# A change to a kernel

A Trainium2 kernel in raw Bass. Each change is traced through the code before it is run; then its result is given, and at the end why.

## The inputs

From the reference program:

~~~python
kernel_name = 'mk_seq_preln_d1_jaxref_r8_a2981b'
_drawn_inputs = setup_inputs
def setup_inputs(seed: int=0):
    np.random.seed(seed)
    _w = jnp.asarray
    def _L0_attn_setup():
        import jax, jax.numpy as jnp
        import numpy as np
        D_K, D_MODEL, NUM_HEADS = (64, 128, 16)
        def _xavier(key, shape):
            fan_in, fan_out = (shape[-2], shape[-1])
            limit = float(np.sqrt(6.0 / (fan_in + fan_out)))
            return jax.random.uniform(key, shape, jnp.float32, -limit, limit)
        key = jax.random.key(seed)
        kx, kq, kk, kv, ko = jax.random.split(key, 5)
        x = jax.random.normal(kx, (2, 256, D_MODEL), dtype=jnp.float32)
        w_q = _xavier(kq, (NUM_HEADS, D_MODEL, D_K))
        w_k = _xavier(kk, (NUM_HEADS, D_MODEL, D_K))
        w_v = _xavier(kv, (NUM_HEADS, D_MODEL, D_K))
        w_o = _xavier(ko, (NUM_HEADS * D_K, D_MODEL))
        return {'x': x, 'w_q': w_q, 'w_k': w_k, 'w_v': w_v, 'w_o': w_o}
    _L0_attn_in = _L0_attn_setup()
    def _L0_ffn_setup():
        import math
        import jax, jax.numpy as jnp
        import numpy as np
        B, S, D, F, E = (8, 256, 128, 512, 8)
        CAPACITY_FACTOR = 1.0
        key = jax.random.key(seed)
        k1, k2, k3, k4 = jax.random.split(key, 4)
        x = jax.random.normal(k1, (B, S, D), dtype=jnp.float32)
        Wr = jax.random.normal(k2, (D, E), dtype=jnp.float32) * (1.0 / math.sqrt(D))
        W1 = jax.random.normal(k3, (E, D, F), dtype=jnp.float32) * (1.0 / math.sqrt(D))
        W2 = jax.random.normal(k4, (E, F, D), dtype=jnp.float32) * (1.0 / math.sqrt(F))
        return {'x': x, 'Wr': Wr, 'W1': W1, 'W2': W2}
    _L0_ffn_in = _L0_ffn_setup()
    _d = {'L0_attn_x': _L0_attn_in['x'], 'L0_attn_w_q': _L0_attn_in['w_q'], 'L0_attn_w_k': _L0_attn_in['w_k'], 'L0_attn_w_v': _L0_attn_in['w_v'], 'L0_attn_w_o': _L0_attn_in['w_o'], 'L0_ffn_Wr': _L0_ffn_in['Wr'], 'L0_ffn_W1': _L0_ffn_in['W1'], 'L0_ffn_W2': _L0_ffn_in['W2']}
    _x0 = _d['L0_attn_x']
    _d['L0_attn_x'] = jax.random.normal(jax.random.fold_in(jax.random.key(seed), 1), (4, 1024, 128), dtype=_x0.dtype)
    del _x0
    return _d
def setup_inputs(seed=0):
    import zlib
    import numpy as np
    out = dict(_drawn_inputs(seed))
    spreads = {}
    factors = {}
    for name, (base, spread) in spreads.items():
        noise = np.random.default_rng([zlib.crc32(name.encode()), seed]).standard_normal(out[name].shape)
        drawn = base * np.exp(spread * noise) if base else spread * noise
        out[name] = jnp.asarray(drawn.astype(out[name].dtype))
    for name, factor in factors.items():
        out[name] = (out[name] * factor).astype(out[name].dtype)
    return out
~~~

## The kernel

This version passes the check below. Parts that the changes do not touch are left out, as marked.

~~~python
from contextlib import ExitStack
import concourse.bass as bass
from concourse import mybir
F32 = mybir.dt.float32
F32R = mybir.dt.float32r
I32 = mybir.dt.int32
U32 = mybir.dt.uint32
BF16 = mybir.dt.bfloat16
ALU = mybir.AluOpType
ACT = mybir.ActivationFunctionType
AX_X = mybir.AxisListType.X
P = 128
HALF = 512
EPS = 1e-5
QK_AT = {0: 0, 1: 1, 4: 2, 6: 3}
V_AT = {8: 0, 9: 1}
C_AT = {17: 0, 25: 1}
SUM_AT = {24: 0, 28: 1}
RECIP_AT = {25: (0, 0), 26: (0, 1), 27: (0, 2), 28: (0, 3), 29: (1, 0), 30: (1, 1), 31: (1, 2), 32: (1, 3)}
WO_AT = {14: 0, 19: 1}
MAX_FROM, MAX_TO = 4, 25
UNITS = 32
LOW_Q, LOW_K = 1, 2
Z_AT = {3: 0, 4: 1}
STATS_AT = 1
NORM_AT = 10
TURN_AT = {11: 0, 12: 1}
SUM_COPY_AT = {15: 0, 16: 1}
LOGITS_AT = 20
SHARE_AT = 22
RANKS_AT = 23
EARLY_TURN_AT = [{11: (1, 0), 12: (1, 1), 20: (2, 0), 21: (2, 1)}, {11: (3, 0), 12: (3, 1)}]
RESIDUAL_AFTER = 4
def max_units(u):
    def before(v):
        return UNITS * min(max(v - MAX_FROM, 0), MAX_TO - MAX_FROM) // (MAX_TO - MAX_FROM)
    return range(before(u), before(u + 1))
def block_kernel(nc, x_in, w_q, w_k, w_v, w_o, w_r, w_1, w_2, out):
    B, S, D = x_in.shape
    H, _, DK = w_q.shape
    E, _, F = w_1.shape
    T = B * S
    TT = T // P
    QT = S // P
    KT = S // P
    PAIRS = B * H // 2
    HP = H // 2
    CAP = -(-T // E)
    FC = F // P
    ST = CAP // P
    SCALE = 1.0 / float(DK) ** 0.5
    NB = 8
    KB = DK + NB
    RING = 4
# ... lines 55 to 62 left out
    W = 2 * D + 2
    slots_d = nc.dram_tensor("tokens_by_slot", (E * CAP, W), F32, kind="Internal").ap()
    out_rows = out.rearrange("b s d -> (b s) d")
    with ExitStack() as ctx:
        def sb(name, shape, dt=F32):
            return ctx.enter_context(nc.sbuf_tensor(name, shape, dt))
        def sem(name):
            return ctx.enter_context(nc.semaphore(name))
# ... lines 71 to 78 left out
        rows = sb("rows", [P, QT, W])
# ... lines 80 to 85 left out
        seen = sb("seen", [P, B + 1, E])
        cols = sb("routing_columns", [P, 6, TT])
        scatter_at = sb("scatter_at", [P, TT], I32)
        with ExitStack() as later:
            def sb_later(name, shape):
                return later.enter_context(nc.sbuf_tensor(name, shape, F32))
# ... lines 92 to 96 left out
        kA = [[sb(f"kA{i}{p}", [P, S], F32R) for p in range(2)] for i in range(2)]
        qA = [[sb(f"qA{i}{p}", [P, S], F32R) for p in range(2)] for i in range(2)]
        kB = [[sb(f"kB{i}{p}", [KB, S], F32R) for p in range(2)] for i in range(2)]
        qB = [[sb(f"qB{i}{p}", [KB, S], F32R) for p in range(2)] for i in range(2)]
# ... lines 101 to 104 left out
        V = [sb(f"V{i}", [P, KT * P]) for i in range(2)]
# ... lines 106 to 108 left out
        rc = sb("rc", [P, S])
        mxp = [sb(f"mxp{p}", [P, QT, 2]) for p in range(2)]
        mxw = [sb(f"mxw{p}", [P, KB]) for p in range(2)]
        rowmask = sb("rowmask", [KB, S])
        ones = sb("ones", [P, DK])
        XE = min(E, RING * 2 * S // (ST * W))
        def xe(e):
            at = (e % XE) * ST * W
            return ring[:, at:at + ST * W].rearrange("p (n w) -> p n w", w=W)
        def P_tile(kt, p, half):
            at = ((kt % RING) * 2 + p) * S + half * HALF
            return ring[:, at:at + HALF]
        ps_s = [ctx.enter_context(nc.psum_tensor(f"ps_s{i}", [P, HALF], F32)) for i in range(2)]
        ps_m = [ctx.enter_context(nc.psum_tensor(f"ps_m{i}", [P, HALF], F32)) for i in range(2)]
        ps_z = [ctx.enter_context(nc.psum_tensor(f"ps_z{i}", [P, HALF], F32)) for i in range(2)]
        ps_x = [ctx.enter_context(nc.psum_tensor(f"ps_x{i}", [P, HALF], F32)) for i in range(2)]
# ... lines 125 to 134 left out
        h_ready = sem("h_ready")
        residual_ready = sem("residual_ready")
        h_turned = sem("h_turned")
        hT_ready = sem("hT_ready")
        qk_done = sem("qk_done")
        qk_cast = sem("qk_cast")
        qk_copied = [sem(f"qk_copied{p}") for p in range(2)]
        qk_low = sem("qk_low")
        v_done = sem("v_done")
        v_copied = sem("v_copied")
        m_done = sem("m_done")
        maxed = sem("maxed")
        mx_ready = sem("mx_ready")
        c_done = sem("c_done")
        c_placed = sem("c_placed")
        scores_ready = sem("scores_ready")
        exp_done = sem("exp_done")
        pv_done = sem("pv_done")
        summed = sem("summed")
# ... lines 154 to 184 left out
        def h_tok(b):
            return rows[:, :, (b % 2) * D:(b % 2 + 1) * D]
        block = ctx.enter_context(nc.Block())
        PAIR_LOOP = (PAIRS - 6) // 2
        LAST_BY_PE = 2
        ROUTE_FROM = PAIRS - 4
        assert 8 * (B - 1) + 2 <= ROUTE_FROM + B - 2 and PAIRS - 1 - ROUTE_FROM == B - 1
        @block.sync
        def _(sp):
            for b in range(B):
                sp.dma_start(x2[:, b * S:(b + 1) * S].rearrange("p (n d) -> p n d", d=D),
                             x_t[b]).then_inc(x_loaded[b], 16)
            sp.dma_start(wr[:, :], w_r).then_inc(wr_loaded, 16)
            def load_weights(j, par):
                hp, b = j % HP, j // HP
                view = wst[par][:, 0:4 * DK].rearrange("p (h t k) -> p h t k", h=2, t=2)
                sp.dma_start(view[:, :, 0, :], wq_d[:, bass.ds(2 * hp, 2), :]).then_inc(w_loaded[par], 16)
                sp.dma_start(view[:, :, 1, :], wk_d[:, bass.ds(2 * hp, 2), :]).then_inc(w_loaded[par], 16)
                sp.dma_start(wst[par][:, 4 * DK:6 * DK].rearrange("p (h k) -> p h k", h=2),
                             wv_d[:, bass.ds(2 * hp, 2), :]).then_inc(w_loaded[par], 16)
                if not (isinstance(j, int) and j == 0):
                    sp.wait_ge(hT_ready, 2 * b + 2)
                    sp.dma_start(hTs[par][:, :], hT[:, bass.ds(b * S, S)]).then_inc(w_loaded[par], 16)
            def load_wo(j, par):
                sp.dma_start(wo[par][:, :].rearrange("p (o d) -> p o d", o=1),
                             wo_d[:, bass.ds(j % HP, 1), :]).then_inc(wo_loaded[par], 16)
# ... lines 211 to 213 left out
            def copy_high(j, par):
                for use in range(4):
                    p, half = divmod(use, 2)
                    c = slice(half * HALF, (half + 1) * HALF)
                    sp.wait_ge(qk_cast, 4 * j + use + 1)
                    sp.dma_start(qA[par][p][DK:P, c].bitcast(F32), qA[par][p][0:DK, c].bitcast(F32)).then_inc(qk_copied[p], 16)
                    sp.dma_start(kB[par][p][0:DK, c].bitcast(F32), kA[par][p][DK:P, c].bitcast(F32)).then_inc(qk_copied[p], 16)
            def transfers(j, par):
                copy_high(j, par)
                if not (isinstance(j, int) and j < 3):
                    sp.wait_ge(wo_done, 2 * j - 4)
                    load_wo(j - 1, 1 - par)
                if not (isinstance(j, int) and j == PAIRS - 1):
                    sp.wait_ge(v_done, 2 * j)
                    load_weights(j + 1, 1 - par)
            copy_high(0, 0)
            for j in range(1, 3):
                transfers(j, j % 2)
            sp.wait_ge(rows_cleared, 2)
            for n in range(E * CAP // S):
                sp.dma_start(slots_d[n * S:(n + 1) * S, :].rearrange("(p n) w -> p n w", p=P),
                             rows[:, :, :]).then_inc(slots_cleared, 16)
            with sp.Fori(0, PAIR_LOOP - 1) as i:
                for q in range(2):
                    transfers(2 * i + 3 + q, 1 - q)
            for j in range(2 * PAIR_LOOP + 1, PAIRS):
                transfers(j, j % 2)
            sp.wait_ge(wo_done, 2 * PAIRS - 4)
            load_wo(PAIRS - 1, (PAIRS - 1) % 2)
            sp.wait_ge(scores_ready, UNITS * PAIRS)
            sp.dma_start(w1_sb[:, :].rearrange("p (e f) -> p e f", e=E),
                         w_1.rearrange("e d f -> d e f")).then_inc(w1_loaded, 16)
# ... lines 246 to 262 left out
        def _(pool):
# ... lines 264 to 275 left out
            def then(ins):
                steps[0] += 1
                ins.then_inc(root_chain, 1)
                pool.wait_ge(root_chain, steps[0])
            def inverse_root(n):
                v, y, t = (roots[:, n, k, :] for k in range(3))
                pool.wait_ge(moments_ready, n + 1)
                then(pool.tensor_scalar(v, moments[:, n, :, 1], EPS, None, ALU.add))
                then(pool.tensor_scalar(y.bitcast(I32), v.bitcast(I32), -0.5, float(0x5F3759DF), ALU.mult, ALU.add))
                for step in range(4):
                    then(pool.tensor_tensor(t, y, y, ALU.mult))
                    then(pool.tensor_tensor(t, t, v, ALU.mult))
                    then(pool.tensor_scalar(t, t, -0.5, 1.5, ALU.mult, ALU.add))
                    if step < 3:
                        then(pool.tensor_tensor(y, y, t, ALU.mult))
                pool.tensor_tensor(y, y, t, ALU.mult).then_inc(root_ready, 1)
            def residual(b):
                pool.wait_ge(h_ready, b + 1)
                at = x2[:, b * S:(b + 1) * S].rearrange("p (t d) -> p t d", d=D)
                pool.tensor_tensor(at, at, h_tok(b), ALU.add).then_inc(residual_ready, 1)
            for b in range(2):
                inverse_root(b)
            for b in range(2):
                residual(b)
            def number_rows(b):
                if b == 0:
                    pool.wait_ge(slots_cleared, 16 * (E * CAP // S))
                else:
                    pool.wait_ge(scattered[b - 1], 16 * QT)
                pool.iota(rows[:, :, W - 1].bitcast(I32), pattern=[[P, QT]], base=b * S,
                          channel_multiplier=1).then_inc(row_numbers, 1)
            def scatter(b):
                pool.wait_ge(row_numbers, b + 1)
                pool.wait_ge(index_ready, b + 1)
                pool.wait_ge(sum_copied, 2 * b + 2)
                for t in range(QT):
                    i = b * QT + t
                    pool.indirect_dma_start(
                        out=slots_d, in_=rows[:, t, :], in_offset=None,
                        out_offset=bass.IndirectOffsetOnAxis(ap=scatter_at[:, i:i + 1].bitcast(U32), axis=0),
                        bounds_check=E * CAP - 1, oob_is_err=False).then_inc(scattered[b], 16)
            def add_up(j, par, early=None, routes=None, upto=KT):
                if routes is not None:
                    inverse_root(B + routes)
                    number_rows(routes)
                if early is not None:
                    inverse_root(early)
                for kt in range(1, upto):
                    if early is not None and kt == RESIDUAL_AFTER + 1:
                        residual(early)
                    if routes is not None and kt == KT - 1:
                        scatter(routes)
                    for p in range(2):
                        a = acc[par][:, p * S:(p + 1) * S]
                        n = 2 * (kt - 1) + p
                        pool.wait_ge(exp_done, UNITS * j + 4 * kt + 3 + p)
                        if kt > 1:
                            pool.wait_ge(summed, 14 * j + n - 1)
                        before = a if kt > 1 else ring[:, p * S:(p + 1) * S]
                        now = ring[:, ((kt % RING) * 2 + p) * S:((kt % RING) * 2 + p + 1) * S]
                        pool.tensor_tensor(a, before, now, ALU.add).then_inc(summed, 1)
            for j in range(2):
                add_up(j, j, early=2 + j)
            with pool.Fori(0, ROUTE_FROM // 2 - 1) as i:
                for par in range(2):
                    add_up(2 * i + 2 + par, par)
            for b in range(B - 1):
                add_up(ROUTE_FROM + b, b % 2, routes=b)
            add_up(PAIRS - 1, 1, upto=KT - LAST_BY_PE)
            inverse_root(2 * B - 1)
            number_rows(B - 1)
            scatter(B - 1)
            pool.wait_ge(residual_stored, 16 * B)
            for e in range(E):
                for n in range(ST):
                    pool.wait_ge(ye_ready, e * ST + n + 1)
                    pool.indirect_dma_start(
                        out=out_rows, in_=ye[e % 2][:, n * D:(n + 1) * D], in_offset=None,
                        out_offset=bass.IndirectOffsetOnAxis(ap=xe(e)[:, n, W - 1:W].bitcast(U32), axis=0),
                        bounds_check=T - 1, oob_is_err=False).then_inc(stored[e % 2], 16)
        @block.scalar
        def _(act):
            def copy_turned(n, into, done, turned):
                act.wait_ge(turned, n + 1)
                act.activation(into, ps_x[n % 2][:, :], ACT.Copy).then_inc(done, 1)
            def copy_hT(b, g):
                n = 2 * b + g
                copy_turned(n, hT[:, n * HALF:(n + 1) * HALF], hT_ready, h_turned)
            for g in range(2):
                copy_hT(0, g)
            def copy_h2T(b, g):
                if b > 0:
                    act.wait_ge(logits_done, b)
                copy_turned(2 * b + g, h2T[:, g * HALF:(g + 1) * HALF], h2T_ready, h2_turned)
            def copy_sums(b, g):
                act.wait_ge(h2_ready, b + 1)
                at = b * S + g * HALF
                act.activation(rows[:, g * QT // 2:(g + 1) * QT // 2, D:2 * D],
                               x2[:, at:at + HALF].rearrange("p (t d) -> p t d", d=D), ACT.Copy).then_inc(sum_copied, 1)
            def shares(b):
                act.wait_ge(shifted, b + 1)
                e = ex[:, b * QT:(b + 1) * QT, :]
                act.activation(e, e, ACT.Exp).then_inc(route_exp, 1)
            def cast_qk(j, par, use):
                p, half = divmod(use, 2)
                c = slice(half * HALF, (half + 1) * HALF)
                b = ps_x[use % 2]
                act.wait_ge(qk_done, 4 * j + use + 1)
                act.activation(qA[par][p][0:DK, c], b[0:DK, :], ACT.Copy)
                act.activation(kA[par][p][DK:P, c], b[DK:P, :], ACT.Copy).then_inc(qk_cast, 1)
            def copy_v(j, par, half):
                act.wait_ge(v_done, 2 * j + half + 1)
                act.activation(V[par][:, half * HALF:(half + 1) * HALF], ps_x[half][:, :],
                               ACT.Copy).then_inc(v_copied, 1)
            def copy_z(j, half, first=False):
                act.wait_ge(pv_done, 2 * KT * (j + 1) - 1 + half)
                if not first:
                    act.wait_ge(z_ready, 2 * j - 1 + half)
                act.activation(zr[:, half * HALF:(half + 1) * HALF], ps_z[half][:, :], ACT.Copy).then_inc(z_copied, 1)
            def unit(j, u, first):
                kt, half, p = u // 4, (u // 2) % 2, u % 2
                if not (first and kt < RING):
                    was = kt - RING if kt >= RING else kt - RING + KT
                    back = j if kt >= RING else j - 1
                    if p == 0:
                        act.wait_ge(pv_done, 2 * KT * back + 2 * was + half + 1)
                    if half == 0:
                        act.wait_ge(summed, 14 * back + 2 * (max(was, 1) - 1) + p + 1)
                act.wait_ge(scores_ready, UNITS * j + u + 1)
                act.activation(P_tile(kt, p, half), ps_s[u % 2][:, :], ACT.Exp, scale=SCALE).then_inc(exp_done, 1)
            def pair(j, par, first=False, second=False, last=False, routes=None):
                for u in range(UNITS):
                    unit(j, u, first)
                    if first or second:
                        if u in EARLY_TURN_AT[j]:
                            copy_hT(*EARLY_TURN_AT[j][u])
                    if routes is not None:
                        if u - 1 in TURN_AT:
                            copy_h2T(routes, TURN_AT[u - 1])
                        if u in SUM_COPY_AT:
                            copy_sums(routes, SUM_COPY_AT[u])
                        if u == SHARE_AT:
                            shares(routes)
                    if not last and u in QK_AT:
                        cast_qk(j + 1, 1 - par, QK_AT[u])
                    if not last and u in V_AT:
                        copy_v(j + 1, 1 - par, V_AT[u])
                    if not first and u in Z_AT:
                        copy_z(j - 1, Z_AT[u], first=second)
            for use in range(4):
                cast_qk(0, 0, use)
            for half in range(2):
                copy_v(0, 0, half)
            pair(0, 0, first=True)
            pair(1, 1, second=True)
            with act.Fori(0, PAIR_LOOP) as i:
                for par in range(2):
# ... lines 433 to 443 left out
            for e in range(E):
                act.wait_ge(xe_turned, e + 1)
                if e >= 2:
                    act.wait_ge(up_done, FC * (e - 1))
                act.activation(xeT[e % 2][:, :], ps_x[e % 2][:, :], ACT.Copy).then_inc(xeT_ready, 1)
        @block.vector
        def _(dve):
            dve.memset(ident[:, :], 1.0).then_inc(dve_consts, 1)
            dve.memset(rowmask[:, :], 1.0).then_inc(dve_consts, 1)
            dve.memset(upper[:, :], 1.0).then_inc(dve_consts, 1)
            dve.memset(hot_b[:, :, QT * E:(QT + 1) * E], 0.0).then_inc(dve_consts, 1)
# ... lines 455 to 462 left out
            def then(ins):
                steps[0] += 1
                ins.then_inc(chain, 1)
                dve.wait_ge(chain, steps[0])
            def find_moments(n, b):
                if n > 0:
                    dve.wait_ge(moments_ready, n)
                for t in range(QT):
                    i = b * QT + t
                    ins = dve.bn_stats(moment_parts[:, t, :], x2[:, i * D:(i + 1) * D])
                then(ins)
                for t in range(QT):
                    ins = dve.bn_aggr(moments[:, n, t, :], moment_parts[:, t, :])
                ins.then_inc(moments_ready, 1)
            def normalise(n, b, tile, done):
                dve.wait_ge(moments_ready, n + 1)
                dve.wait_ge(root_ready, n + 1)
                for t in range(QT):
                    i = b * QT + t
                    ins = dve.tensor_scalar(tile(t), x2[:, i * D:(i + 1) * D], moments[:, n, t, 0:1],
                                            roots[:, n, 1, t:t + 1], ALU.subtract, ALU.mult)
                ins.then_inc(done, 1)
            def first_moments(b):
                dve.wait_ge(x_loaded[b], 16)
                find_moments(b, b)
            def first_norm(b):
                if b >= 2:
                    dve.wait_ge(residual_ready, b - 1)
                    dve.wait_ge(h_turned, 2 * (b - 1))
                normalise(b, b, lambda t: h_tok(b)[:, t, :], h_ready)
            def clear_rows():
                dve.wait_ge(residual_ready, B)
                dve.wait_ge(h_turned, 2 * B)
                dve.memset(rows[:, :, :], 0.0).then_inc(rows_cleared, 1)
                dve.wait_ge(rows_cleared, 1)
                dve.memset(rows[:, :, W - 1].bitcast(I32), T).then_inc(rows_cleared, 1)
# ... lines 499 to 502 left out
            def wide(a):
                return a.rearrange("p (t o) -> p t o", o=1).to_broadcast([P, QT, E])
            def of(b):
                t = slice(b * QT, (b + 1) * QT)
                return [a[:, t, :] for a in (lg, ex, hot, cand)] + [cols[:, k, t] for k in range(6)]
            def second_moments(b):
                dve.wait_ge(wo_added, 2 * HP * (b + 1))
                find_moments(B + b, b)
            def second_norm(b):
                dve.wait_ge(row_numbers, b + 1)
                normalise(B + b, b, lambda t: rows[:, t, 0:D], h2_ready)
            def choose(b):
                l, x, h, c, top, total, first_e, rank, past, slot = of(b)
                dve.wait_ge(logits_done, b + 1)
                dve.wait_ge(consts, 4)
                then(dve.tensor_copy(l, ps_x[0][:, 0:QT * E].rearrange("p (t e) -> p t e", e=E)))
                then(dve.tensor_reduce(top, l, AX_X, ALU.max))
                dve.tensor_tensor(x, l, wide(top), ALU.subtract).then_inc(shifted, 1)
                then(dve.tensor_tensor(h, l, wide(top), ALU.is_equal))
                then(dve.scalar_tensor_tensor(out=c, in0=h, scalar=-float(E), in1=iota_e, op0=ALU.mult, op1=ALU.add))
                then(dve.tensor_reduce(first_e, c, AX_X, ALU.min))
                then(dve.tensor_tensor(h, c, wide(first_e), ALU.is_equal))
                dve.tensor_copy(hot_b[:, b, 0:QT * E].rearrange("p (t e) -> p t e", e=E), h).then_inc(onehot_ready, 1)
            def find_slots(b):
                l, x, h, c, top, total, first_e, rank, past, slot = of(b)
                base = seen[:, b, :].rearrange("p (o e) -> p o e", o=1)
                made = ps_x[1][:, 0:(QT + 1) * E].rearrange("p (t e) -> p t e", e=E)
                dve.wait_ge(ranks_done, b + 1)
                then(dve.tensor_tensor(c, made[:, 0:QT, :], base.to_broadcast([P, QT, E]), ALU.add))
                dve.tensor_tensor(seen[:, b + 1:b + 2, :], made[:, QT:QT + 1, :], base, ALU.add)
                then(dve.tensor_tensor(l, h, c, ALU.mult))
                then(dve.tensor_reduce(rank, l, AX_X, ALU.add))
                dve.tensor_scalar(past, rank, float(CAP), float(E * CAP), ALU.is_ge, ALU.mult)
                then(dve.tensor_scalar(slot, first_e, float(E), float(CAP), ALU.add, ALU.mult))
                then(dve.tensor_tensor(slot, slot, rank, ALU.add))
                dve.tensor_tensor(scatter_at[:, b * QT:(b + 1) * QT], slot, past, ALU.add)
                dve.wait_ge(route_exp, b + 1)
                then(dve.tensor_reduce(total, x, AX_X, ALU.add))
                dve.reciprocal(rows[:, :, 2 * D], total).then_inc(index_ready, 1)
            def low_qk(j, par, use, of_q):
                p, half = divmod(use, 2)
                c = slice(half * HALF, (half + 1) * HALF)
                b = ps_x[use % 2]
                if of_q:
                    dve.wait_ge(qk_cast, 4 * j + use + 1)
                    dve.tensor_tensor(qB[par][p][0:DK, c], b[0:DK, :], qA[par][p][0:DK, c].bitcast(F32), ALU.subtract)
                else:
                    dve.tensor_tensor(kA[par][p][0:DK, c], b[DK:P, :], kA[par][p][DK:P, c].bitcast(F32),
                                      ALU.subtract).then_inc(qk_low, 1)
            def reduce_max(j, m):
                p, qt, kh = m // 16, (m // 2) % 8, m % 2
                dve.wait_ge(m_done, UNITS * j + m + 1)
                dve.tensor_reduce(mxp[p][:, qt, kh:kh + 1], ps_m[m % 2][:, :], AX_X, ALU.max).then_inc(maxed, 1)
                if m % 16 == 15:
                    dve.wait_ge(maxed, UNITS * j + m + 1)
                    dve.tensor_reduce(mxw[p][:, DK:KB], mxp[p][:, :, :], AX_X, ALU.max).then_inc(mx_ready, 1)
            def place_max(j, par, p):
                dve.wait_ge(c_done, 2 * j + p + 1)
                rows = ps_x[p][DK:KB, 0:P].rearrange("r (o q) -> r o q", o=1).to_broadcast([NB, QT, P])
                dve.tensor_tensor(qB[par][p][DK:KB, :].rearrange("r (t q) -> r t q", q=P), rows,
                                  rowmask[DK:KB, :].rearrange("r (t q) -> r t q", q=P), ALU.mult).then_inc(c_placed, 1)
            def recip(j, half, quarter):
                c = half * HALF + quarter * P
                if quarter == 0:
                    dve.wait_ge(sums_done, 2 * j + half + 1)
                dve.reciprocal(rc[:, c:c + P], ps_x[half][:, quarter * P:(quarter + 1) * P]).then_inc(recip_done, 1)
                if quarter == 3:
                    dve.wait_ge(recip_done, 8 * j + 4 * half + 4)
                    dve.wait_ge(z_copied, 2 * j + half + 1)
                    d = slice(half * HALF, (half + 1) * HALF)
                    dve.tensor_tensor(zT[:, d], zr[:, d], rc[:, d], ALU.mult).then_inc(z_ready, 1)
            def add_wo(j, g):
                dve.wait_ge(wo_done, 2 * j + g + 1)
                at = x2[:, bass.ds((j // HP) * S + g * HALF, HALF)]
                dve.tensor_tensor(at, ps_x[g][:, :], at, ALU.add).then_inc(wo_added, 1)
            def pair(j, par, first=False, second=False, last=False, routes=None):
                for u in range(UNITS + 1):
                    if first or second:
                        if u == STATS_AT:
                            first_moments(2 + j)
                        if u == NORM_AT:
                            first_norm(2 + j)
                    if second and u == UNITS:
                        clear_rows()
                    if routes is not None:
                        if u == STATS_AT:
                            second_moments(routes)
                        if u == NORM_AT:
                            second_norm(routes)
                        if u - 1 == LOGITS_AT:
                            choose(routes)
                        if u - 1 == RANKS_AT:
                            find_slots(routes)
                    if not last and u - 1 in C_AT:
                        place_max(j + 1, 1 - par, C_AT[u - 1])
                    if not last:
                        for m in max_units(u):
                            reduce_max(j + 1, m)
                        if u - LOW_Q in QK_AT:
                            low_qk(j + 1, 1 - par, QK_AT[u - LOW_Q], True)
                        if u - LOW_K in QK_AT:
                            low_qk(j + 1, 1 - par, QK_AT[u - LOW_K], False)
                    if not (first or second) and u - 1 in WO_AT:
                        add_wo(j - 2, WO_AT[u - 1])
                    if not first and u in RECIP_AT:
                        recip(j - 1, *RECIP_AT[u])
            for use in range(4):
                low_qk(0, 0, use, True)
                low_qk(0, 0, use, False)
            for m in range(UNITS):
                reduce_max(0, m)
            for p in range(2):
                place_max(0, 0, p)
            pair(0, 0, first=True)
            pair(1, 1, second=True)
            with dve.Fori(0, PAIR_LOOP) as i:
# ... lines 619 to 633 left out
            def finish(e):
                dve.wait_ge(down_done, e + 1)
                if e >= 2:
                    dve.wait_ge(stored[e % 2], 16 * ST * (e // 2))
                for n in range(ST):
                    dve.scalar_tensor_tensor(out=ye[e % 2][:, n * D:(n + 1) * D], in0=ps_z[e % 2][:, n * D:(n + 1) * D],
                                             scalar=xe(e)[:, n, 2 * D:2 * D + 1], in1=xe(e)[:, n, D:2 * D],
                                             op0=ALU.mult, op1=ALU.add).then_inc(ye_ready, 1)
            for e in range(E):
                if e >= 2:
# ... lines 644 to 653 left out
        def _(pe):
            pe.wait_ge(consts, 4)
            pe.wait_ge(dve_consts, 13)
            def turn_h(b, g):
                pe.wait_ge(h_ready, b + 1)
                for i in range(4):
                    mm = pe.transpose(ps_x[g][:, i * P:(i + 1) * P], h_tok(b)[:, 4 * g + i, :], ident[:, :])
                mm.then_inc(h_turned, 1)
            def turned(j, par):
                return hT if isinstance(j, int) and j == 0 else hTs[par]
            def project_qk(j, par, use):
                p, half = divmod(use, 2)
                if use == 0:
                    pe.wait_ge(w_loaded[par], 64 * (j // 2) + (64 if par else 48))
                pe.matmul(ps_x[use % 2][:, :], wst[par][:, p * P:(p + 1) * P],
                          turned(j, par)[:, half * HALF:(half + 1) * HALF], start=True, stop=True).then_inc(qk_done, 1)
            def project_v(j, par, half):
                pe.wait_ge(qk_low, 4 * j + 2 + half + 1)
                for i in range(4):
                    t = 4 * half + i
                    mm = pe.matmul(ps_x[half][:, i * P:(i + 1) * P], turned(j, par)[:, t * P:(t + 1) * P],
                                   wst[par][:, 4 * DK:6 * DK], start=True, stop=True)
                mm.then_inc(v_done, 1)
            def max_scores(j, par, m):
                p, qt, kh = m // 16, (m // 2) % 8, m % 2
                if m % 16 == 0:
                    pe.wait_ge(qk_low, 4 * j + 2 * p + 2)
                    pe.wait_ge(qk_copied[p], 64 * j + 64)
                if not (isinstance(j, int) and j == 0 and m < 2):
                    pe.wait_ge(maxed, UNITS * j + m - 1)
                pe.matmul(ps_m[m % 2][:, :], qA[par][p][:, qt * P:(qt + 1) * P],
                          kA[par][p][:, kh * HALF:(kh + 1) * HALF], start=True, stop=True).then_inc(m_done, 1)
            def turn_max(j, p):
                pe.wait_ge(mx_ready, 2 * j + p + 1)
                pe.transpose(ps_x[p][0:KB, 0:P], mxw[p][:, :], ident[:, :]).then_inc(c_done, 1)
            def scores(j, par, u):
                kt, half, p = u // 4, (u // 2) % 2, u % 2
                if u < 2:
                    pe.wait_ge(c_placed, 2 * j + u + 1)
                if not (isinstance(j, int) and j == 0 and u < 2):
                    pe.wait_ge(exp_done, UNITS * j + u - 1)
                c = slice(half * HALF, (half + 1) * HALF)
                k = slice(kt * P, (kt + 1) * P)
                pe.matmul(ps_s[u % 2][:, :], kA[par][p][:, k], qA[par][p][:, c], start=True, stop=False)
                pe.matmul(ps_s[u % 2][:, :], kB[par][p][:, k], qB[par][p][:, c], start=False,
                          stop=True).then_inc(scores_ready, 1)
            def values(j, par, kt, half, first=False):
                if kt == 0:
                    pe.wait_ge(v_copied, 2 * j + 2)
                    if not first:
                        pe.wait_ge(z_copied, 2 * j - 1 + half)
                for p in range(2):
                    mm = pe.matmul(ps_z[half][p * DK:(p + 1) * DK, :],
                                   V[par][:, kt * P + p * DK:kt * P + (p + 1) * DK], P_tile(kt, p, half),
                                   start=(kt == 0), stop=(kt == KT - 1))
                mm.then_inc(pv_done, 1)
            def softmax_sums(j, par, half, by_pe=0):
                pe.wait_ge(summed, 14 * j + 14 - 2 * by_pe)
                for p in range(2):
                    at = p * S + half * HALF
                    parts = [acc[par][:, at:at + HALF]] + [P_tile(kt, p, half) for kt in range(KT - by_pe, KT)]
                    for i, part in enumerate(parts):
                        mm = pe.matmul(ps_x[half][p * DK:(p + 1) * DK, :], ones[:, :], part,
                                       start=(i == 0), stop=(i == len(parts) - 1))
                mm.then_inc(sums_done, 1)
            def project_out(j, par, g):
                pe.wait_ge(wo_loaded[par], 16 * (j // 2) + 16)
                pe.wait_ge(z_ready, 2 * j + g + 1)
                for i in range(4):
                    t = 4 * g + i
                    mm = pe.matmul(ps_x[g][:, i * P:(i + 1) * P], zT[:, t * P:(t + 1) * P], wo[par][:, :],
                                   start=True, stop=True)
                mm.then_inc(wo_done, 1)
            def turn_h2(b, g):
                pe.wait_ge(h2_ready, b + 1)
                for i in range(4):
                    mm = pe.transpose(ps_x[g][:, i * P:(i + 1) * P], rows[:, 4 * g + i, 0:D], ident[:, :])
                mm.then_inc(h2_turned, 1)
            def make_logits(b):
                pe.wait_ge(wr_loaded, 16)
                pe.wait_ge(h2T_ready, 2 * b + 2)
                for t in range(QT):
                    mm = pe.matmul(ps_x[0][:, t * E:(t + 1) * E], h2T[:, t * P:(t + 1) * P], wr[:, :],
                                   start=True, stop=True)
                mm.then_inc(logits_done, 1)
            def count_ranks(b):
                pe.wait_ge(onehot_ready, b + 1)
                made = ps_x[1][:, 0:(QT + 1) * E].rearrange("p (t e) -> p t e", e=E)
                pe.matmul(ps_x[1][:, 0:(QT + 1) * E], upper[:, :], hot_b[:, b, :], start=True, stop=False,
                          skip_group_check=True)
                for t in range(QT):
                    one = hot_b[:, b, t * E:(t + 1) * E].rearrange("p (o e) -> p o e", o=1)
                    mm = pe.matmul(made[:, t + 1:QT + 1, :], ones_b[:, :], one.to_broadcast([P, QT - t, E]),
                                   start=False, stop=(t == QT - 1), skip_group_check=True)
                mm.then_inc(ranks_done, 1)
            def pair(j, par, first=False, second=False, last=False, routes=None):
                nxt = 1 - par
                for u in range(UNITS):
# ... lines 752 to 762 left out
                    if not last and u in QK_AT:
                        use = QK_AT[u]
                        if use >= 2:
                            pe.wait_ge(qk_low, 4 * (j + 1) + use - 1)
                        elif first or second:
                            pe.wait_ge(c_placed, 2 * j + use + 1)
                        else:
                            pe.wait_ge(recip_done, 8 * (j - 2) + 4 * use + 4)
                        project_qk(j + 1, nxt, use)
                    if not last and u in V_AT:
                        project_v(j + 1, nxt, V_AT[u])
                    if (first or second) and u in EARLY_TURN_AT[j]:
                        b, g = EARLY_TURN_AT[j][u]
                        if u < min(C_AT):
                            pe.wait_ge(v_copied, 2 * (j + 1) + g + 1)
                        elif g == 0:
                            pe.wait_ge(c_placed, 2 * (j + 1) + 1)
                        else:
                            pe.wait_ge(hT_ready, 2 * b)
                        turn_h(b, g)
# ... lines 783 to 801 left out
                            pe.wait_ge(wo_added, 2 * (j - 2) + p + 1)
                        turn_max(j + 1, p)
                    if routes is not None and u == LOGITS_AT:
                        pe.wait_ge(c_placed, 2 * (j + 1) + 1)
                        make_logits(routes)
                    if routes is not None and u == RANKS_AT:
                        pe.wait_ge(wo_added, 2 * (j - 2) + 2)
                        count_ranks(routes)
                    if not first and u in SUM_AT:
# ... lines 811 to 813 left out
                        elif routes is not None and half == 0:
                            pe.wait_ge(onehot_ready, routes + 1)
                        else:
                            pe.wait_ge(c_placed, 2 * (j + 1) + half + 1)
                        softmax_sums(j - 1, nxt, half)
                    for m in ms[1:]:
                        max_scores(j + 1, nxt, m)
            for g in range(2):
                turn_h(0, g)
            for use in range(4):
                if use < 2:
                    pe.wait_ge(hT_ready, 2)
                else:
                    pe.wait_ge(qk_low, use - 1)
                project_qk(0, 0, use)
            for half in range(2):
# ... lines 830 to 843 left out
            pair(last, 1, last=True)
            pe.wait_ge(exp_done, UNITS * PAIRS)
            for half in range(2):
                values(last, 1, KT - 1, half)
# ... lines 848 to 860 left out
            def turn_tokens(e):
                pe.wait_ge(xe_loaded[e % XE], 16 * (e // XE + 1))
                if e >= 2:
                    pe.wait_ge(xeT_ready, e - 1)
                for i in range(ST):
                    mm = pe.transpose(ps_x[e % 2][:, i * P:(i + 1) * P], xe(e)[:, i, 0:D], ident[:, :])
                mm.then_inc(xe_turned, 1)
            def down(e):
                if e >= 2:
                    pe.wait_ge(ye_ready, ST * (e - 1))
                pe.wait_ge(relu_done, FC * (e + 1))
                for st in range(ST):
                    for c in range(FC):
                        mm = pe.matmul(ps_z[e % 2][:, st * P:(st + 1) * P],
                                       rT[e % 2][:, c * HALF + st * P:c * HALF + (st + 1) * P],
                                       w2_sb[:, (c * E + e) * D:(c * E + e + 1) * D], start=(c == 0), stop=(c == FC - 1))
                mm.then_inc(down_done, 1)
# ... lines 878 to 893 left out
_INS = ["L0_attn_x", "L0_attn_w_q", "L0_attn_w_k", "L0_attn_w_v", "L0_attn_w_o", "L0_ffn_Wr", "L0_ffn_W1", "L0_ffn_W2"]
def kernel(**inputs):
# ... lines 896 to 901 left out
    for name in _INS:
        a = _np.ascontiguousarray(inputs[name])
        arrays[f"in_{name}"] = a
        args.append(nc.dram_tensor(f"in_{name}", a.shape, _mybir.dt.from_np(a.dtype), kind="ExternalInput").ap())
    shape = inputs["L0_attn_x"].shape
    args.append(nc.dram_tensor("out_0", shape, _mybir.dt.float32, kind="ExternalOutput").ap())
# ... lines 908 to 911 left out
~~~

## The check

Each version is built for the chip and then run in the instruction-level simulator with its race detector on. The run must end, and the outputs must be finite and agree with the reference within bounds. A version can fail by a data race, a semaphore race, a deadlock, NaN or inf, wrong values, a read of memory that it has not written, or a refusal by the build. The simulator fills memory that was never written with NaN and refuses most reads of bytes that still belong to an earlier tile.

## Change 1, to the kernel above

~~~diff
--- before.py
+++ after.py
@@ -30,6 +30,7 @@
 SHARE_AT = 22
 RANKS_AT = 23
 EARLY_TURN_AT = [{11: (1, 0), 12: (1, 1), 20: (2, 0), 21: (2, 1)}, {11: (3, 0), 12: (3, 1)}]
+PLACE_BEFORE = {4: 0, 6: 1}
 RESIDUAL_AFTER = 4
 def max_units(u):
     def before(v):
@@ -109,6 +110,7 @@
         rc = sb("rc", [P, S])
         mxp = [sb(f"mxp{p}", [P, QT, 2]) for p in range(2)]
         mxw = [sb(f"mxw{p}", [P, KB]) for p in range(2)]
+        mxr = [sb(f"mxr{p}", [KB, P]) for p in range(2)]
         rowmask = sb("rowmask", [KB, S])
         ones = sb("ones", [P, DK])
         XE = min(E, RING * 2 * S // (ST * W))
@@ -138,7 +140,9 @@
         hT_ready = sem("hT_ready")
         qk_done = sem("qk_done")
         qk_cast = sem("qk_cast")
-        qk_copied = [sem(f"qk_copied{p}") for p in range(2)]
+        q_again = sem("q_again")
+        k_copied = sem("k_copied")
+        qk_copied = sem("qk_copied")
         qk_low = sem("qk_low")
         v_done = sem("v_done")
         v_copied = sem("v_copied")
@@ -146,6 +150,7 @@
         maxed = sem("maxed")
         mx_ready = sem("mx_ready")
         c_done = sem("c_done")
+        c_copied = sem("c_copied")
         c_placed = sem("c_placed")
         scores_ready = sem("scores_ready")
         exp_done = sem("exp_done")
@@ -216,8 +221,12 @@
                     p, half = divmod(use, 2)
                     c = slice(half * HALF, (half + 1) * HALF)
                     sp.wait_ge(qk_cast, 4 * j + use + 1)
-                    sp.dma_start(qA[par][p][DK:P, c].bitcast(F32), qA[par][p][0:DK, c].bitcast(F32)).then_inc(qk_copied[p], 16)
-                    sp.dma_start(kB[par][p][0:DK, c].bitcast(F32), kA[par][p][DK:P, c].bitcast(F32)).then_inc(qk_copied[p], 16)
+                    done = qk_copied if p else k_copied
+                    if p == 1:
+                        sp.dma_start(qA[par][p][DK:P, c].bitcast(F32),
+                                     qA[par][p][0:DK, c].bitcast(F32)).then_inc(done, 16)
+                    sp.dma_start(kB[par][p][0:DK, c].bitcast(F32),
+                                 kA[par][p][DK:P, c].bitcast(F32)).then_inc(done, 16)
             def transfers(j, par):
                 copy_high(j, par)
                 if not (isinstance(j, int) and j < 3):
@@ -314,13 +323,22 @@
                         out=slots_d, in_=rows[:, t, :], in_offset=None,
                         out_offset=bass.IndirectOffsetOnAxis(ap=scatter_at[:, i:i + 1].bitcast(U32), axis=0),
                         bounds_check=E * CAP - 1, oob_is_err=False).then_inc(scattered[b], 16)
-            def add_up(j, par, early=None, routes=None, upto=KT):
+            def place_max(j, par, p):
+                pool.wait_ge(c_copied, 2 * j + p + 1)
+                spread = mxr[p][DK:KB, :].rearrange("r (o q) -> r o q", o=1).to_broadcast([NB, QT, P])
+                pool.tensor_tensor(qB[par][p][DK:KB, :].rearrange("r (t q) -> r t q", q=P), spread,
+                                   rowmask[DK:KB, :].rearrange("r (t q) -> r t q", q=P), ALU.mult).then_inc(c_placed, 1)
+                pool.wait_ge(c_placed, 2 * j + p + 1)
+            def add_up(j, par, early=None, routes=None, upto=KT, last=False):
                 if routes is not None:
                     inverse_root(B + routes)
                     number_rows(routes)
                 if early is not None:
                     inverse_root(early)
                 for kt in range(1, upto):
+                    if not last and kt in PLACE_BEFORE:
+                        pool.wait_ge(summed, 14 * j + 2 * (kt - 1))
+                        place_max(j + 1, 1 - par, PLACE_BEFORE[kt])
                     if early is not None and kt == RESIDUAL_AFTER + 1:
                         residual(early)
                     if routes is not None and kt == KT - 1:
@@ -334,6 +352,9 @@
                         before = a if kt > 1 else ring[:, p * S:(p + 1) * S]
                         now = ring[:, ((kt % RING) * 2 + p) * S:((kt % RING) * 2 + p + 1) * S]
                         pool.tensor_tensor(a, before, now, ALU.add).then_inc(summed, 1)
+            pool.wait_ge(residual_ready, 2)
+            for p in range(2):
+                place_max(0, 0, p)
             for j in range(2):
                 add_up(j, j, early=2 + j)
             with pool.Fori(0, ROUTE_FROM // 2 - 1) as i:
@@ -341,7 +362,7 @@
                     add_up(2 * i + 2 + par, par)
             for b in range(B - 1):
                 add_up(ROUTE_FROM + b, b % 2, routes=b)
-            add_up(PAIRS - 1, 1, upto=KT - LAST_BY_PE)
+            add_up(PAIRS - 1, 1, upto=KT - LAST_BY_PE, last=True)
             inverse_root(2 * B - 1)
             number_rows(B - 1)
             scatter(B - 1)
@@ -383,10 +404,19 @@
                 act.wait_ge(qk_done, 4 * j + use + 1)
                 act.activation(qA[par][p][0:DK, c], b[0:DK, :], ACT.Copy)
                 act.activation(kA[par][p][DK:P, c], b[DK:P, :], ACT.Copy).then_inc(qk_cast, 1)
+            def cast_q_again(j, par, half):
+                act.wait_ge(qk_cast, 4 * j + half + 1)
+                c = slice(half * HALF, (half + 1) * HALF)
+                act.activation(qA[par][0][DK:P, c], qA[par][0][0:DK, c], ACT.Copy).then_inc(q_again, 1)
             def copy_v(j, par, half):
                 act.wait_ge(v_done, 2 * j + half + 1)
                 act.activation(V[par][:, half * HALF:(half + 1) * HALF], ps_x[half][:, :],
                                ACT.Copy).then_inc(v_copied, 1)
+            def copy_max(j, p):
+                act.wait_ge(c_done, 2 * j + p + 1)
+                if not (isinstance(j, int) and j == 0):
+                    act.wait_ge(c_placed, 2 * j + p - 1)
+                act.activation(mxr[p][DK:KB, :], ps_x[p][DK:KB, 0:P], ACT.Copy).then_inc(c_copied, 1)
             def copy_z(j, half, first=False):
                 act.wait_ge(pv_done, 2 * KT * (j + 1) - 1 + half)
                 if not first:
@@ -418,14 +448,22 @@
                             shares(routes)
                     if not last and u in QK_AT:
                         cast_qk(j + 1, 1 - par, QK_AT[u])
+                    if not last and QK_AT.get(u - 1, 2) < 2:
+                        cast_q_again(j + 1, 1 - par, QK_AT[u - 1])
                     if not last and u in V_AT:
                         copy_v(j + 1, 1 - par, V_AT[u])
+                    if not last and u in C_AT:
+                        copy_max(j + 1, C_AT[u])
                     if not first and u in Z_AT:
                         copy_z(j - 1, Z_AT[u], first=second)
             for use in range(4):
                 cast_qk(0, 0, use)
+                if use < 2:
+                    cast_q_again(0, 0, use)
             for half in range(2):
                 copy_v(0, 0, half)
+            for p in range(2):
+                copy_max(0, p)
             pair(0, 0, first=True)
             pair(1, 1, second=True)
             with act.Fori(0, PAIR_LOOP) as i:
@@ -556,11 +594,6 @@
                 if m % 16 == 15:
                     dve.wait_ge(maxed, UNITS * j + m + 1)
                     dve.tensor_reduce(mxw[p][:, DK:KB], mxp[p][:, :, :], AX_X, ALU.max).then_inc(mx_ready, 1)
-            def place_max(j, par, p):
-                dve.wait_ge(c_done, 2 * j + p + 1)
-                rows = ps_x[p][DK:KB, 0:P].rearrange("r (o q) -> r o q", o=1).to_broadcast([NB, QT, P])
-                dve.tensor_tensor(qB[par][p][DK:KB, :].rearrange("r (t q) -> r t q", q=P), rows,
-                                  rowmask[DK:KB, :].rearrange("r (t q) -> r t q", q=P), ALU.mult).then_inc(c_placed, 1)
             def recip(j, half, quarter):
                 c = half * HALF + quarter * P
                 if quarter == 0:
@@ -593,8 +626,6 @@
                             choose(routes)
                         if u - 1 == RANKS_AT:
                             find_slots(routes)
-                    if not last and u - 1 in C_AT:
-                        place_max(j + 1, 1 - par, C_AT[u - 1])
                     if not last:
                         for m in max_units(u):
                             reduce_max(j + 1, m)
@@ -611,8 +642,6 @@
                 low_qk(0, 0, use, False)
             for m in range(UNITS):
                 reduce_max(0, m)
-            for p in range(2):
-                place_max(0, 0, p)
             pair(0, 0, first=True)
             pair(1, 1, second=True)
             with dve.Fori(0, PAIR_LOOP) as i:
@@ -678,7 +707,10 @@
                 p, qt, kh = m // 16, (m // 2) % 8, m % 2
                 if m % 16 == 0:
                     pe.wait_ge(qk_low, 4 * j + 2 * p + 2)
-                    pe.wait_ge(qk_copied[p], 64 * j + 64)
+                    if p == 0:
+                        pe.wait_ge(q_again, 2 * j + 2)
+                    else:
+                        pe.wait_ge(qk_copied, 64 * j + 64)
                 if not (isinstance(j, int) and j == 0 and m < 2):
                     pe.wait_ge(maxed, UNITS * j + m - 1)
                 pe.matmul(ps_m[m % 2][:, :], qA[par][p][:, qt * P:(qt + 1) * P],
@@ -688,6 +720,8 @@
                 pe.transpose(ps_x[p][0:KB, 0:P], mxw[p][:, :], ident[:, :]).then_inc(c_done, 1)
             def scores(j, par, u):
                 kt, half, p = u // 4, (u // 2) % 2, u % 2
+                if u == 0:
+                    pe.wait_ge(k_copied, 32 * j + 32)
                 if u < 2:
                     pe.wait_ge(c_placed, 2 * j + u + 1)
                 if not (isinstance(j, int) and j == 0 and u < 2):
@@ -765,7 +799,7 @@
                         if use >= 2:
                             pe.wait_ge(qk_low, 4 * (j + 1) + use - 1)
                         elif first or second:
-                            pe.wait_ge(c_placed, 2 * j + use + 1)
+                            pe.wait_ge(c_copied, 2 * j + use + 1)
                         else:
                             pe.wait_ge(recip_done, 8 * (j - 2) + 4 * use + 4)
                         project_qk(j + 1, nxt, use)
@@ -776,7 +810,7 @@
                         if u < min(C_AT):
                             pe.wait_ge(v_copied, 2 * (j + 1) + g + 1)
                         elif g == 0:
-                            pe.wait_ge(c_placed, 2 * (j + 1) + 1)
+                            pe.wait_ge(c_copied, 2 * (j + 1) + 1)
                         else:
                             pe.wait_ge(hT_ready, 2 * b)
                         turn_h(b, g)
@@ -802,7 +836,7 @@
                             pe.wait_ge(wo_added, 2 * (j - 2) + p + 1)
                         turn_max(j + 1, p)
                     if routes is not None and u == LOGITS_AT:
-                        pe.wait_ge(c_placed, 2 * (j + 1) + 1)
+                        pe.wait_ge(c_copied, 2 * (j + 1) + 1)
                         make_logits(routes)
                     if routes is not None and u == RANKS_AT:
                         pe.wait_ge(wo_added, 2 * (j - 2) + 2)
@@ -814,7 +848,7 @@
                         elif routes is not None and half == 0:
                             pe.wait_ge(onehot_ready, routes + 1)
                         else:
-                            pe.wait_ge(c_placed, 2 * (j + 1) + half + 1)
+                            pe.wait_ge(c_copied, 2 * (j + 1) + half + 1)
                         softmax_sums(j - 1, nxt, half)
                     for m in ms[1:]:
                         max_scores(j + 1, nxt, m)
~~~

### Trace

1. The hunks, in order.
- `PLACE_BEFORE = {4: 0, 6: 1}`: Pool trips that place the maxima.
- New SBUF `mxr[p]`, [72, 128] fp32 (DK=64, NB=8, KB=72).
- Semaphores: `q_again`, `k_copied`, a single `qk_copied`, `c_copied`.
- `copy_high`: for p=0 only the kB DMA, on `k_copied`; for p=1 both DMAs, on `qk_copied`.
- Pool `place_max`: reads `mxr`, `rowmask`, writes `qB[par][p][64:72]`, increments `c_placed`.
- `add_up` calls it at kt=4 and 6; the prologue calls it for pair 0; `last=True` on the final pair.
- ACT `cast_q_again` writes `qA[par][0][64:128]`; `copy_max` copies `ps_x[p][64:72, 0:128]` to `mxr`.
- DVE `place_max` and its calls removed.
- PE: `max_scores` and `scores` take new waits; four printed `ps_x` guards move from `c_placed` to `c_copied`.

2. Constants: S=1024, QT=KT=8, PAIRS=32, ROUTE_FROM=28. `mxr` adds 1024 bytes a partition; the total cannot be formed from the printed lines, and the growth is small.

3. DMA counts. Per pair `k_copied` gains 2×16=32 and `qk_copied` 4×16=64. `scores` waits `k_copied, 32 * j + 32` (32, 544 at j=16, 1024 at j=31); `max_scores` waits `qk_copied, 64 * j + 64`. Both are full totals.
Can a DMA of pair j+1 fill pair j's count? The Trainium skill, "DMA: Bandwidth & Descriptors", states that two DMAs in flight on one semaphore can meet a wait early. The first kB DMA of pair j+1 waits `qk_cast, 4(j+1)+1`, which needs `project_qk(j+1, use 0)` on PE at u=0 of pair j.

4. So `k_copied` turns on whether `scores(j, par, 0)` precedes `project_qk(j+1)` inside u=0. The call of `scores` lies in the left-out lines of `pair`. The printed structure puts the QK block after those lines. For j=0: SP's `transfers(1, 1)` waits `qk_cast` 5; ACT issues that cast after `unit(0, 0)`, which waits `scores_ready, 1`. That increment sits behind PE's `wait_ge(k_copied, 32)`. In general `unit(j, 0)` precedes `cast_qk(j+1, use 0)` on ACT, so the increments of pair j+1 come only after the wait of pair j has passed. That closes it without the unseen lines. For `qk_copied`, the wait of pair j falls at m=16 during pair j−1, before `scores(j)`, and the next increments follow use 2 in pair j.

5. `cast_q_again` reads `qA[par][0][0:DK, c]`, written by the first activation of `cast_qk`, which carries no increment; the second carries `qk_cast`. The wait `qk_cast, 4 * j + half + 1` is on that second one. The Trainium skill, "PSUM — Partial Sum Buffer", states that the ScalarE queue is strict FIFO, and the removed DMA read these bytes behind the same wait. The wait gives the same-engine semaphore. Calls: `QK_AT.get(u - 1, 2) < 2` holds at u=1 (half 0) and u=2 (half 1) only; u=5 and u=7 give 2 and 3. `q_again` gains 2 a pair: 2 after the prologue, 64 after j=31, matching `2 * j + 2`. The next increments come in pair j, after the m=0 wait.

6. Legality of that copy. The output starts at partition 64, the input at 0, 64 partitions each. `copy_max` and `cast_qk` keep partitions aligned; DVE's `low_qk` shifts 64 to 0. For an ACT shift, and for a float32r ACT input without `.bitcast(F32)`, the Trainium skill does not say. Every other non-PE read of `qA` and `kA` is bitcast. This stays an open risk of refusal, not a finding.

7. Overwrite of `qA[par][0][64:128]`: its readers are `max_scores(j-2)` and `scores(j-2)`. The write for pair j+1 happens on ACT in pair j after all exps of pair j−1, each behind `scores_ready`; pair j−1 was the last reader of that parity. Ordered.

8. `mxr`. Writer `copy_max(j, p)` waits `c_done, 2j+p+1` and `c_placed, 2j+p-1`, which is the placing of (j−1, p): for j=1, p=0 the value 1; for j=31, p=1 the value 62. Reader waits `c_copied, 2j+p+1`. Only rows 64:72 are written and read. Pool touches SBUF only: `mxr`, `rowmask`, `qB`, all from partition 64. Pool now writes a float32r tile, as DVE did; for GpSimd the Trainium skill does not say.

9. `rowmask`: DVE memsets it to 1.0; further set-up is left out. Pool's first read in `place_max` follows `c_copied` 1, which follows `c_done`, which follows PE's `consts, 4` and `dve_consts, 13`. The chain orders the printed write.

10. `qB[1-par][p][64:72]` overwrite in `add_up(j)`: last readers are `scores(j-1)`. At kt=4 Pool has passed `exp_done, 32j + 16`, beyond all of pair j−1. `scores` keeps `c_placed, 2j+u+1`, now counted by Pool in order p=0, p=1, each self-waited.

11. Deadlock at kt=4. Pool waits `summed, 14j+6` (its own three trips), then `c_copied, 2(j+1)+1`, issued by ACT at u=17. ACT's `unit(j, 16)` (kt=4, was=0) needs `summed, 14j+1`; u=17 needs 14j+2. Both are met. `turn_max` needs `mx_ready` from DVE and, in the printed branch, `wo_added`, neither behind Pool's kt≥4. `residual(early)` sits at kt=5; `clear_rows` needs it only at the end of pair 1.

12. Deadlock at kt=6. Pool waits `summed, 14j+10`, then `c_copied, 2(j+1)+2` from u=25. ACT at u=24 (kt=6, was=2) needs 14j+3, u=25 needs 14j+4. At u=28 and 29 it needs 14j+5 and 14j+6. All precede the stall. PE's `softmax_sums(j-1)` needs `summed` of pair j−1 only. In routing pairs `copy_sums` (u=15) needs `h2_ready`, from `inverse_root` and `number_rows` at the head of `add_up`; `scatter` at kt=7 comes after. No cycle.

13. Prologue. Pool waits `residual_ready, 2`, from its own two residuals; `residual(1)` needs `h_ready, 2`. DVE's first norms are in left-out lines before `low_qk`. ACT copies the turned batch 1 (`copy_hT`) in pair 0 and needs `scores`, hence `c_placed`, hence Pool past `residual(1)`. `pair` calls only `first_norm(2 + j)`, so norms 0 and 1 are outside the pairs and not behind `c_placed`.

14. `ps_x` guards. The last reader of the transposed maxima is now `copy_max`, so `c_copied` has the counts `c_placed` had: `project_qk(1, use 0)` waits 1; `softmax_sums` half 1 at u=28 waits 2(j+1)+2, issued at u=25. Waits lost with DVE's block: only `c_done`. DVE's later `ps_x` reads (`choose`, `find_slots`, `recip`, `add_wo`, `low_qk`) each come behind a wait that covers the PE write (for `low_qk` through ACT's `qk_cast`). `recip(half 0)` follows `softmax_sums` at u=24, behind `c_copied` or `onehot_ready`; `add_wo` g=1 at u=20 is bank 1, before `turn_max(p=1)` by `wo_added`. ACT's `copy_hT(2, 0)` follows `copy_max` on the same bank through `h_turned`. Any left-out `c_placed` wait implies `c_copied`; those lines are not judged.

15. Weighing. No certain fault follows from the printed lines. Counts agree on first, middle and last pairs, and both Pool stalls are released by ACT units that need earlier sums only. The open risk is refusal of the shifted float32r copy or the Pool float32r write. The riskiest new access is `cast_q_again`'s read of `qA[par][0][0:DK, c]`, closed by `act.wait_ge(qk_cast, 4 * j + half + 1)`; its consumer is closed by `pe.wait_ge(q_again, 2 * j + 2)`. The version is expected to pass.

Verdict before the run: it passes the check (chance of passing: 66 in 100).

### Result

The version passed the check.

## Why change 1 passed

A near version failed with a data race:

~~~text
RaceCondition: Serialization hazard (Pool instruction with Q7 core 4 reading SBUF partitions 64-79 then Pool instruction with Q7 core 0 reading SBUF partitions 64-79): the earlier instruction is Pool instruction #47 and engine Pool is only synchronized with Pool instructions through #45 when the current instruction issues; two Q7 cores both reading, or both writing, the same 16 SBUF partitions at the same time can corrupt data and hang the Pool engine (seen on trn2 hardware). Make the Pool engine wait for the earlier instruction's completion before it issues the current one.
Earlier instruction:
[cut]
~~~

From that version to this one:

~~~diff
--- before.py
+++ after.py
@@ -329,4 +329,5 @@
                 pool.tensor_tensor(qB[par][p][DK:KB, :].rearrange("r (t q) -> r t q", q=P), spread,
                                    rowmask[DK:KB, :].rearrange("r (t q) -> r t q", q=P), ALU.mult).then_inc(c_placed, 1)
+                pool.wait_ge(c_placed, 2 * j + p + 1)
             def add_up(j, par, early=None, routes=None, upto=KT, last=False):
                 if routes is not None:
@@ -337,4 +338,5 @@
                 for kt in range(1, upto):
                     if not last and kt in PLACE_BEFORE:
+                        pool.wait_ge(summed, 14 * j + 2 * (kt - 1))
                         place_max(j + 1, 1 - par, PLACE_BEFORE[kt])
                     if early is not None and kt == RESIDUAL_AFTER + 1:
@@ -351,4 +353,5 @@
                         now = ring[:, ((kt % RING) * 2 + p) * S:((kt % RING) * 2 + p + 1) * S]
                         pool.tensor_tensor(a, before, now, ALU.add).then_inc(summed, 1)
+            pool.wait_ge(residual_ready, 2)
             for p in range(2):
                 place_max(0, 0, p)
~~~

The weakest place is Pool's new `place_max`. Its `tensor_tensor` has operands `mxr[p][DK:KB, :]`, `rowmask[DK:KB, :]` and `qB[par][p][DK:KB, :]`, all starting at partition 64. Q7 cores are counted from an operand's start partition, so core 0 serves partitions 64-79 there. In the neighbouring `residual` and `add_up` instructions, which start at partition 0, core 4 serves them.

The deciding rule comes from the message: two Q7 cores both reading, or both writing, the same 16 partitions at once can corrupt data and hang Pool, even on different tensors. The Trainium skill, "GPSIMD Engine Reference", adds that consecutive Pool instructions are no barrier between cores.

Three waits fence the calls, one before and one after each. `pool.wait_ge(residual_ready, 2)` drains both residuals before the prologue calls. `pool.wait_ge(summed, 14 * j + 2 * (kt - 1))` drains every add issued so far: 14j+6 at kt=4, 14j+10 at kt=6. `pool.wait_ge(c_placed, 2 * j + p + 1)` holds the next instruction until the placing completes.

The near version lacked all three. Its message shows core 4 first (#47), then core 0, with Pool synchronized only through #45. That is likely `residual(1)` followed by the prologue's `place_max(0, 0, 0)`. No run with a single wait removed is shown. In the original kernel `place_max` ran on DVE, so the printed Pool lines had no such pair.

The trace in hindsight. The forecast was right, but its reasons missed the risk that mattered. Steps 10 to 13 named the three Pool waits, with correct counts where they gave one, yet tested them only for count order and deadlock, never as fences between Q7 cores; step 8 noted the start at partition 64 and drew nothing from it. Step 15 named `cast_q_again` as the riskiest access; the near run points at Pool's `place_max`. The pass settles the build doubts of steps 6 and 8: the shifted float32r ACT copy and the Pool float32r write are accepted, which settles nothing about the chip. Steps 9, 13 and 14 rested partly on left-out lines.

To carry over. When an instruction moves to Pool and its operands start at a different partition from those of its Pool neighbours, work out which Q7 core serves each 16 partitions in each instruction. Check for a completion wait both before and after it, even where the tensors differ.
